# A change to a kernel

A Trainium2 kernel in raw Bass. Each change is traced through the code before it is run; then its result is given, and at the end why.

## The inputs

From the reference program:

~~~python
kernel_name = 'mk_adaln_ffn_d1_seqx_r2_5ca7ce'
_drawn_inputs = setup_inputs
def setup_inputs(seed: int=0):
    np.random.seed(seed)
    _w = jnp.asarray
    def _rec_inputs():
        import jax
        import jax.numpy as jnp
        _rk = jax.random.key(seed)
        x = -7.109e-05 + 0.9999 * jax.random.normal(jax.random.fold_in(_rk, 1), (32, 128, 2048), jnp.float32)
        _lenS = 128 - jax.random.randint(jax.random.fold_in(_rk, 7), (32,), 0, max(1, 128 // 4) + 1, jnp.int32)
        _lenS2 = 128 - jax.random.randint(jax.random.fold_in(_rk, 8), (32,), 0, max(1, 128 // 4) + 1, jnp.int32)
        itok_B_0_30 = jax.random.randint(jax.random.fold_in(_rk, 11), (32,), 0, 31, jnp.int32)
        return (x, itok_B_0_30)
    x, itok_B_0_30 = _rec_inputs()
    def _L0_cond_setup():
        import jax, jax.numpy as jnp
        import numpy as np
        B, C, D, T, S = (64, 128, 128, 2048, 32)
        key = jax.random.key(seed)
        k1, k2, k3 = jax.random.split(key, 3)
        x = jax.random.normal(k1, (B, C, T), dtype=jnp.float32)
        subjects = jax.random.randint(k2, (B,), 0, S, dtype=jnp.int64)
        weights = jax.random.normal(k3, (S, C, D), dtype=jnp.float32) * (1.0 / np.sqrt(C))
        return {'x': x, 'subjects': subjects, 'weights': weights}
    _L0_cond_all = _L0_cond_setup()
    _L0_cond_in = {k: v for k, v in _L0_cond_all.items() if k in ('weights',)}
    del _L0_cond_all
    def _L0_ffn_setup():
        import jax, jax.numpy as jnp
        import numpy as np
        BATCH, TOK, DIM, OUT = (4, 1024, 2048, 2048)
        E, R, TOP_K = (8, 16, 2)
        SCALING = 16.0 / R
        key = jax.random.key(seed)
        ks = jax.random.split(key, 6)
        return {'x': jax.random.normal(ks[0], (BATCH, TOK, DIM), dtype=jnp.float32), 'W_base': jax.random.normal(ks[1], (OUT, DIM), dtype=jnp.float32) / np.sqrt(DIM), 'b_base': jax.random.normal(ks[2], (OUT,), dtype=jnp.float32) * 0.01, 'W_gate': jax.random.normal(ks[3], (E, DIM), dtype=jnp.float32) * 0.01, 'A': jax.random.normal(ks[4], (E, R, DIM), dtype=jnp.float32) / np.sqrt(DIM), 'B': jax.random.normal(ks[5], (OUT, OUT // OUT * R * 0 + R), dtype=jnp.float32)[None].repeat(E, 0) * 0.0 + jax.random.normal(ks[5], (E, OUT, R), dtype=jnp.float32) * 0.02}
    _L0_ffn_all = _L0_ffn_setup()
    _L0_ffn_in = {k: v for k, v in _L0_ffn_all.items() if k in ('W_base', 'b_base', 'W_gate', 'A', 'B')}
    del _L0_ffn_all
    return {'x': x, 'itok_B_0_30': itok_B_0_30, 'L0_cond_weights': _L0_cond_in['weights'], 'L0_ffn_W_base': _L0_ffn_in['W_base'], 'L0_ffn_b_base': _L0_ffn_in['b_base'], 'L0_ffn_W_gate': _L0_ffn_in['W_gate'], 'L0_ffn_A': _L0_ffn_in['A'], 'L0_ffn_B': _L0_ffn_in['B']}
def setup_inputs(seed=0):
    import zlib
    import numpy as np
    out = dict(_drawn_inputs(seed))
    spreads = {}
    factors = {'L0_ffn_b_base': 8.0}
    for name, (base, spread) in spreads.items():
        noise = np.random.default_rng([zlib.crc32(name.encode()), seed]).standard_normal(out[name].shape)
        drawn = base * np.exp(spread * noise) if base else spread * noise
        out[name] = jnp.asarray(drawn.astype(out[name].dtype))
    for name, factor in factors.items():
        out[name] = (out[name] * factor).astype(out[name].dtype)
    return out
~~~

## The kernel

This version passes the check below. Parts that the changes do not touch are left out, as marked.

~~~python
from contextlib import ExitStack
import concourse.bass as bass
from concourse import mybir
P = 128
NB = 32
T = 2048
O = 2048
KC = T // P
OC = 512
NOC = O // OC
E, R = 8, 16
ER = E * R
HW = ER + E
GK = OC // P
NG = KC // GK
NW = O // P
# ... lines 17 to 24 left out
F32 = mybir.dt.float32
BF16 = mybir.dt.bfloat16
F16 = mybir.dt.float16
U32 = mybir.dt.uint32
# ... lines 29 to 40 stand in the diff
    return b * NG + (SPLIT_W + NG * NW - NG)
def adaln_ffn_kernel(nc, x, idx, w_cond, w_base, b_base, w_gate, a_lora, b_lora, out):
    with ExitStack() as ctx:
        def sb(name, shape, dt=F32):
            return ctx.enter_context(nc.sbuf_tensor(name, shape, dt))
        def bank(name):
            return ctx.enter_context(nc.psum_tensor(name, [P, OC], F32))
        def sem(name):
            return ctx.enter_context(nc.semaphore(name))
        WT = sb("WT", [P, 2, KC, O], F16)
        AT = sb("AT", [P, 2, KC, HW], F16)
        BT = sb("BT", [P, 2, O], F16)
        inv_w = sb("inv_w", [P, O], BF16)
        inv_ag = sb("inv_ag", [P, HW])
        inv_b = sb("inv_b", [P, ER])
        bias = sb("bias", [P, O])
        X = [sb("x_even", [P, T]), sb("x_odd", [P, T])]
        XP = sb("x_parts", [P, 2, T], F16)
        Y = sb("y_parts", [P, 2, KC, P], F16)
        WC = sb("w_cond", [P, P])
        WCP = sb("w_cond_parts", [P, 2, P], F16)
        spare = sb("spare", [P, T])
        scaled_acc = sb("scaled_acc", [P, OC])
        h = sb("h", [P, HW])
        hw = sb("hw", [P, E, R])
        hwT = sb("hwT", [P, 2, P], F16)
        diag = sb("diag", [P, 2, 2, P])
        ident = sb("ident", [P, P])
        ones = sb("ones", [P, P])
        iota_m8 = sb("iota_m8", [P, E])
        idx_sb = sb("idx", [1, NB], I32)
        amax = sb("amax", [P, 2])
        wait_taker = sb("wait_taker", [P, 2])
        amax_all = sb("amax_all", [P, 2])
        clamped = sb("clamped", [P, 2])
        pow2 = sb("pow2", [P, 2])
# ... lines 77 to 86 stand in the diff
        exps = sb("exps", [P, E])
        exp_sum = sb("exp_sum", [P, 1])
        found = sb("found", [P, E])
        first = sb("first", [P, 1])
        pick1 = sb("pick1", [P, E])
# ... lines 92 to 103 left out
        hw_scale = sb("hw_scale", [P, 1])
        hw_inv = sb("hw_inv", [P, 1])
        acc = [bank("acc0"), bank("acc1")]
        delta = [bank("delta0"), bank("delta1")]
# ... lines 108 to 124 stand in the diff
        pool_chain = sem("pool_chain")
        amax_ready = sem("amax_ready")
        amax_shared = sem("amax_shared")
        xw_scale_ready = sem("xw_scale_ready")
# ... lines 129 to 136 stand in the diff
        small_filled = sem("small_filled")
        small_hi = sem("small_hi")
        small_emptied = sem("small_emptied")
        b_reordered = sem("b_reordered")
        bt_copied = sem("bt_copied")
        bt_hi = sem("bt_hi")
        bt_parts = sem("bt_parts")
        h_ready = sem("h_ready")
        shifted_ready = sem("shifted_ready")
        exps_ready = sem("exps_ready")
        hw_ready = sem("hw_ready")
        hwT_filled = sem("hwT_filled")
        hwT_hi = sem("hwT_hi")
        hwT_ready = sem("hwT_ready")
        acc_done = sem("acc_done")
        acc_read = sem("acc_read")
        finished = sem("finished")
        dve_chain = sem("dve_chain")
        rows_w = w_base.rearrange("(n p) t -> n p t", p=P)
        a_rows = a_lora.rearrange("e r t -> (e r) t")
        b_rows = b_lora.rearrange("e (p j) r -> p e (j r)", p=P)
# ... lines 158 to 164 stand in the diff
        @block.sync
        def _(sp):
            def load_xw(b, par):
                load_x(b, par)
                load_w(b)
            def load_x(b, par):
                sp.dma_start(X[par][:, :], x[bass.ds(b, 1)].rearrange("a p t -> p (a t)")).then_inc(x_in[par], 16)
            def load_w(b):
                row = sp.value_load(idx_sb[0:1, bass.ds(b, 1)], min_val=0, max_val=w_cond.shape[0] - 1)
                if not (isinstance(b, int) and b == 0):
                    sp.wait_ge(xw_parts, b)
                sp.dma_start(WC[:, :], w_cond[bass.ds(row, 1)].rearrange("a c d -> c (a d)")).then_inc(w_in, 16)
            def store(b, par):
                for oc in range(NOC):
                    sp.wait_ge(finished, b * NOC + (oc + 1))
                    sp.dma_start(out[bass.ds(b, 1), :, oc * OC:(oc + 1) * OC].rearrange("a p t -> p (a t)"),
# ... lines 181 to 201 stand in the diff
                    sp.dma_start(stage[s], rows_w[bass.ds(q * 4 + s, 1)].rearrange("a p t -> p (a t)")
# ... lines 203 to 211 stand in the diff
            with sp.Fori(0, (NB - 4) // 2) as i:
                for b, par, n in ((i * 2 + 1, 1, i), (i * 2 + 2, 0, i + 1)):
                    store(b, par)
                    sp.wait_ge(out_done[par], (n + 1) * (16 * NOC))
                    load_xw(b + 2, par)
            store(NB - 3, 1)
            sp.wait_ge(out_done[1], 16 * NOC * (NB // 2 - 1))
# ... lines 219 to 221 left out
            for par in range(2):
                sp.wait_ge(out_done[par], 16 * NOC * NB // 2)
        @block.gpsimd
        def _(pool):
            nc.gpsimd.memset(ident[:, :], 0.0).then_inc(pool_chain, 1)
            pool.wait_ge(pool_chain, 1)
            nc.gpsimd.affine_select(out=ident[:, :], in_=ident[:, :], compare_op=ALU.not_equal, fill=1.0, base=0,
                                    pattern=[[-1, P]], channel_multiplier=1).then_inc(consts, 1)
# ... lines 230 to 249 stand in the diff
                    pool.wait_ge(xw_parts, b + 1)
                    add_bias(par)
        @block.scalar
        def _(act):
            def split_x_hi(b, par):
                act.wait_ge(xw_scale_ready, b + 1)
                nc.scalar.activation(XP[:, 0, :], X[par][:, :], ACT.Copy, scale=xw_scale[:, 0:1])
                nc.scalar.activation(WCP[:, 0, :], WC[:, :], ACT.Copy, scale=xw_scale[:, 1:2]).then_inc(xw_hi, 1)
            def split_y_hi(group, banks, j):
                act.wait_ge(tr_filled, group + j + 1)
# ... lines 260 to 270 stand in the diff
            def split_w_hi(r, group):
                for j in range(NG):
                    act.wait_ge(tr_filled, group + j + 1)
                    nc.scalar.activation(WT[:, 0, GK * j:GK * (j + 1), bass.ds(r * P, P)],
                                         chunks(ring, j), ACT.Copy).then_inc(tr_hi, 1)
            def exp_row(b):
                act.wait_ge(shifted_ready, b + 1)
# ... lines 278 to 332 stand in the diff
                exp_row(b)
                split_hwT_hi(b)
                split_x_hi(b + 1, 1 - par)
                for j in range(NG):
# ... lines 337 to 343 left out
        def _(dve):
            chain = {"base": 0, "n": 0}
            def link(ins):
                chain["n"] += 1
                ins.then_inc(dve_chain, 1)
                dve.wait_ge(dve_chain, chain["base"] + chain["n"])
            def power_of_two(dst, src, clamped):
                link(nc.vector.tensor_scalar(clamped, src, TINY, None, ALU.max))
                link(nc.vector.tensor_scalar(dst.bitcast(U32), clamped.bitcast(U32), EXP_MASK, None, ALU.bitwise_and))
            def find_x_maxima(b, par, n):
                dve.wait_ge(x_in[par], 16 * (n + 1))
                nc.vector.tensor_reduce(amax[:, 0:1], X[par][:, :], AX_X, ALU.max, apply_absolute_value=True)
                dve.wait_ge(w_in, 16 * (b + 1))
                nc.vector.tensor_reduce(amax[:, 1:2], WC[:, :], AX_X, ALU.max,
                                        apply_absolute_value=True).then_inc(amax_ready, 1)
            def scale_x(b, par):
                dve.wait_ge(amax_shared, b + 1)
                power_of_two(pow2[:, :], amax_all[:, :], clamped[:, :])
                link(nc.vector.reciprocal(rpow2[:, :], pow2[:, :]))
                nc.vector.tensor_scalar(xw_scale[:, :], rpow2[:, :], TOP, None, ALU.mult).then_inc(xw_scale_ready, 1)
                link(nc.vector.scalar_tensor_tensor(out=y_inv[:, par:par + 1], in0=pow2[:, 0:1], scalar=Y_UNIT,
                                                    in1=pow2[:, 1:2], op0=ALU.mult, op1=ALU.mult))
            def split_x_lo(b, par):
                dve.wait_ge(xw_hi, b + 1)
                nc.vector.scalar_tensor_tensor(out=XP[:, 1, :], in0=X[par][:, :], scalar=xw_scale[:, 0:1],
                                               in1=XP[:, 0, :], op0=ALU.mult, op1=ALU.subtract)
                nc.vector.scalar_tensor_tensor(out=WCP[:, 1, :], in0=WC[:, :], scalar=xw_scale[:, 1:2],
                                               in1=WCP[:, 0, :], op0=ALU.mult, op1=ALU.subtract).then_inc(xw_parts, 1)
            def split_lo(hi, dst, dst_hi, src, down=1.0):
                dve.wait_ge(tr_hi, hi + 1)
                nc.vector.scalar_tensor_tensor(out=dst, in0=src, scalar=down, in1=dst_hi,
                                               op0=ALU.mult, op1=ALU.subtract).then_inc(tr_emptied, 1)
            def split_y_lo(hi, banks, j):
                ks = slice(GK * j, GK * (j + 1))
                split_lo(hi + j, Y[:, 1, ks, :], Y[:, 0, ks, :], chunks(banks, j), Y_DOWN)
# ... lines 379 to 387 stand in the diff
                if scale_dst is None:
                    nc.vector.tensor_scalar(diag[0:p, parity, 0, :], ident[0:p, :], row_rpow2[0:p, :], TOP,
                                            ALU.mult, ALU.mult)
                else:
# ... lines 392 to 397 stand in the diff
                                                    in1=inv_ag[:, :], op0=ALU.mult, op1=ALU.mult))
                link(nc.vector.tensor_reduce(neg_max[:, :], h[:, ER:HW], AX_X, ALU.max, negate=True))
                nc.vector.tensor_scalar(shifted[:, :], h[:, ER:HW], neg_max[:, :], None,
                                        ALU.add).then_inc(shifted_ready, 1)
# ... lines 402 to 426 left out
                link(nc.vector.tensor_reduce(hw_max[:, :], hw_flat, AX_X, ALU.max, apply_absolute_value=True))
                power_of_two(hw_pow2[:, :], hw_max[:, :], hw_clamped[:, :])
                link(nc.vector.reciprocal(hw_rpow2[:, :], hw_pow2[:, :]))
                nc.vector.tensor_scalar(hw_inv[:, :], hw_pow2[:, :], 1.0 / TOP, None, ALU.mult)
# ... lines 431 to 491 stand in the diff
                chain["base"], chain["n"] = q * (4 * per_block) + (start - 8 * per_block), 0
# ... lines 493 to 505 stand in the diff
            def period(b, par, n):
                routing(b, par)
                split_hwT_lo(b)
# ... lines 509 to 515 stand in the diff
                    split_y_lo(split_y(b + 1), tr, j)
                finish(b, par, NOC - 1, (NOC - 1) % 2)
            start, per_row = chain["base"] + chain["n"], 26
            with dve.Fori(0, (NB - 2) // 2) as i:
                for k, (b, par, n) in enumerate(((i * 2 + 1, 1, i + 1), (i * 2 + 2, 0, i + 1))):
                    chain["base"], chain["n"] = i * (2 * per_row) + (start + k * per_row), 0
                    period(b, par, n)
                    assert chain["n"] == per_row, chain["n"]
# ... lines 524 to 530 stand in the diff
        def _(pe):
            def three(dst, lhs, rhs, start, stop):
                nc.tensor.matmul(dst, lhs[0], rhs[0], start=start, stop=False)
                nc.tensor.matmul(dst, lhs[0], rhs[1], start=False, stop=False)
                return nc.tensor.matmul(dst, lhs[1], rhs[0], start=False, stop=stop)
            def cond_group(emptied, banks, j):
                if emptied is not None:
                    pe.wait_ge(tr_emptied, emptied)
                for c in range(GK):
                    ks = slice((GK * j + c) * P, (GK * j + c + 1) * P)
                    mm = three(banks[j % len(banks)][:, c * P:(c + 1) * P], [XP[:, s, ks] for s in range(2)],
                               [WCP[:, s, :] for s in range(2)], True, True)
                mm.then_inc(tr_filled, 1)
            def lora_features(b, splits):
                for j in range(NG):
                    pe.wait_ge(tr_emptied, splits + (j + 1))
                    for k in range(GK * j, GK * (j + 1)):
                        mm = three(h_ps[:, 0:HW], [Y[:, s, k, :] for s in range(2)], [AT[:, s, k, :] for s in range(2)],
                                   k == 0, k == KC - 1)
                mm.then_inc(h_ready, 1)
            def base_step(oc, half, k):
                cols = bass.ds(oc * OC, OC)
                three(acc[half][:, :], [Y[:, s, k, :] for s in range(2)], [WT[:, s, k, cols] for s in range(2)],
                      k == 0, k == KC - 1)
            def delta_step(oc, half):
                cols = bass.ds(oc * OC, OC)
                three(delta[half][:, :], [hwT[:, s, :] for s in range(2)], [BT[:, s, cols] for s in range(2)],
# ... lines 558 to 564 stand in the diff
                if emptied is not None:
# ... lines 566 to 630 stand in the diff
                for oc in range(NOC):
                    pe.wait_ge(acc_read, b * NOC + (oc - 1))
                    for k in range(KC):
                        base_step(oc, oc % 2, k)
                        if oc == 1 and k == GK - 1:
                            pe.wait_ge(hwT_ready, b + 1)
# ... lines 637 to 662 left out
    for i, (shape, dtype) in enumerate(_OUTS):
# ... lines 664 to 669 left out
~~~

## The check

Each version is built for the chip and then run in the instruction-level simulator with its race detector on. The run must end, and the outputs must be finite and agree with the reference within bounds. A version can fail by a data race, a semaphore race, a deadlock, NaN or inf, wrong values, a read of memory that it has not written, or a refusal by the build. The simulator fills memory that was never written with NaN and refuses most reads of bytes that still belong to an earlier tile.

## Change 1, to the kernel above

~~~diff
--- before.py
+++ after.py
@@ -29,12 +29,14 @@
 I32 = mybir.dt.int32
 AX_X = mybir.AxisListType.X
 RMAX = bass.bass_isa.ReduceOp.max
-GROUP_A = NG
-GROUP_B = 2 * NG
+GROUP_W0, GROUP_Y0, GROUP_A, GROUP_B = range(0, 4 * NG, NG)
 GROUP_W = 3 * NG
+SPLIT_W0, SPLIT_Y0, SPLIT_A = range(0, 3 * NG, NG)
 SPLIT_W = 2 * NG
-FILL_A, FILL_G, FILL_GT, FILL_W, FILL_B = range(5)
-ROWS_A, ROWS_G, ROWS_W, ROWS_B = range(4)
+FILL_W0, FILL_A, FILL_G, FILL_GT, FILL_W1, FILL_B = range(6)
+FILL_W = 4
+ROWS_W0, ROWS_A, ROWS_G, ROWS_W1, ROWS_B = range(5)
+ROWS_W = 3
 def group_y(b):
     return b * NG + (GROUP_W + NG * NW - NG)
 def split_y(b):
@@ -77,10 +79,11 @@
         rpow2 = sb("rpow2", [P, 2])
         xw_scale = sb("xw_scale", [P, 2])
         y_inv = sb("y_inv", [P, 2])
-        row_sum = sb("row_sum", [P, 2])
+        row_sum = sb("row_sum", [P, 4])
         row_clamped = sb("row_clamped", [P, 1])
         row_pow2 = sb("row_pow2", [P, 1])
         row_rpow2 = sb("row_rpow2", [P, 1])
+        row_scale = sb("row_scale", [P, 4])
         b_scale = sb("b_scale", [P, 1])
         neg_max = sb("neg_max", [P, 1])
         shifted = sb("shifted", [P, E])
@@ -108,17 +111,21 @@
         tr = [bank("tr0"), bank("tr1")]
         ring = tr + [acc[1], delta[1]]
         h_ps = bank("h_ps")
+        hwT_ps = h_ps[:, 2 * P:3 * P]
         small = bank("small")
         xp_f32 = XP[:, :, :].rearrange("p s t -> p (s t)").bitcast(F32)
-        stage = [X[1][:, :], bias[:, :], spare[:, :], xp_f32]
-        STAGE_A, STAGE_G, STAGE_B = range(3)
-        STAGE_BT = STAGE_B
-        b_by_column = WT[:, 1, KC - 2:KC, :].rearrange("p k o -> p (k o)").bitcast(F32)
-        discard = BT[:, 0, :]
+        stage = [X[1][:, :], xp_f32, bias[:, :], spare[:, :]]
+        STAGE_A, STAGE_B = 2, 3
+        gate_staged = BT[0:E, :, :].rearrange("p s o -> p (s o)").bitcast(F32)
+        b_by_column = WT[:, 1, 0:GK, O // 2:O].bitcast(F32)
+        b_transposed = WT[:, 0, 0:GK, O // 2:O].bitcast(F32)
+        discard_a = WT[:, 0, GK:2 * GK, O - OC:O]
+        discard_b = WT[:, 0, 2 * GK:3 * GK, O - OC:O]
         idx_in = sem("idx_in")
         x_in = [sem("x_even_in"), sem("x_odd_in")]
         w_in = sem("w_in")
         stage_in = [sem(f"stage{i}_in") for i in range(4)]
+        gate_in = sem("gate_in")
         bias_in = sem("bias_in")
         out_done = [sem("out_even_done"), sem("out_odd_done")]
         consts = sem("consts")
@@ -129,8 +136,10 @@
         xw_hi = sem("xw_hi")
         xw_parts = sem("xw_parts")
         bias_added = sem("bias_added")
+        row0_bias_added = sem("row0_bias_added")
         rows_summed = sem("rows_summed")
         rows_scale = sem("rows_scale")
+        block_scaled = sem("block_scaled")
         tr_filled = sem("tr_filled")
         tr_hi = sem("tr_hi")
         tr_emptied = sem("tr_emptied")
@@ -158,7 +167,6 @@
         bias_row = b_base.rearrange("(a o) -> a o", a=1).to_broadcast([P, O])
         NJ = O // P
         b_staged = stage[STAGE_B].rearrange("p (e j r) -> p e j r", e=E, j=NJ)
-        b_columns = b_by_column.rearrange("p (j e r) -> p e j r", e=E, j=NJ)
         def chunks(banks, j):
             return banks[j % len(banks)][:, :].rearrange("p (k n) -> p k n", k=GK)
         block = ctx.enter_context(nc.Block())
@@ -181,21 +189,18 @@
                                  X[par][:, oc * OC:(oc + 1) * OC]).then_inc(out_done[par], 16)
             sp.dma_start(idx_sb[:, :], idx.rearrange("(a b) -> a b", a=1)).then_inc(idx_in, 16)
             load_x(0, 0)
-            sp.dma_start(stage[STAGE_A], a_rows).then_inc(stage_in[STAGE_A], 16)
+            sp.dma_start(stage[0], rows_w[0]).then_inc(stage_in[0], 16)
             sp.wait_ge(idx_in, 16)
             load_w(0)
-            sp.dma_start(stage[STAGE_G][0:E, :], w_gate).then_inc(stage_in[STAGE_G], 16)
+            sp.dma_start(stage[STAGE_A], a_rows).then_inc(stage_in[STAGE_A], 16)
             sp.dma_start(stage[STAGE_B].rearrange("p (e n) -> p e n", e=E), b_rows).then_inc(stage_in[STAGE_B], 16)
-            for r in range(4):
-                if r == 0:
-                    sp.wait_ge(tr_filled, GROUP_A + NG)
-                elif r == 1:
-                    sp.wait_ge(small_filled, FILL_GT + 1)
-                elif r == 2:
-                    sp.wait_ge(bt_parts, 1)
-                else:
-                    sp.wait_ge(tr_filled, NG)
-                sp.dma_start(stage[r], rows_w[r]).then_inc(stage_in[r], 16)
+            sp.dma_start(gate_staged, w_gate).then_inc(gate_in, 16)
+            sp.wait_ge(tr_filled, GROUP_Y0 + NG)
+            sp.dma_start(stage[1], rows_w[1]).then_inc(stage_in[1], 16)
+            sp.wait_ge(tr_filled, GROUP_A + NG)
+            sp.dma_start(stage[2], rows_w[2]).then_inc(stage_in[2], 16)
+            sp.wait_ge(b_reordered, 1)
+            sp.dma_start(stage[3], rows_w[3]).then_inc(stage_in[3], 16)
             with sp.Fori(1, NW // 4) as q:
                 for s in range(4):
                     sp.wait_ge(tr_filled, q * (4 * NG) + (GROUP_W + NG * (s - 3)))
@@ -203,9 +208,9 @@
                                  ).then_inc(stage_in[s], 16)
             sp.wait_ge(tr_filled, GROUP_W + NG * (NW - 3))
             load_xw(1, 1)
-            sp.wait_ge(tr_filled, GROUP_W + NG * (NW - 2))
+            sp.wait_ge(tr_filled, GROUP_W + NG * (NW - 1))
             sp.dma_start(bias[:, :], bias_row).then_inc(bias_in, 16)
-            sp.wait_ge(bias_added, 1)
+            sp.wait_ge(row0_bias_added, 1)
             store(0, 0)
             sp.wait_ge(out_done[0], 16 * NOC)
             load_xw(2, 0)
@@ -230,20 +235,39 @@
             for e in range(E):
                 nc.gpsimd.memset(iota_m8[:, e:e + 1], float(e - E)).then_inc(consts, 1)
             nc.gpsimd.memset(ones[:, :], 1.0).then_inc(consts, 1)
+            def take_wait(waited_for):
+                nc.gpsimd.tensor_tensor(wait_taker[:, :], waited_for[:, 0:2], ones[:, 0:2], ALU.mult)
             def share_maxima(b):
                 pool.wait_ge(amax_ready, b + 1)
-                nc.gpsimd.tensor_tensor(wait_taker[:, :], amax[:, :], ones[:, 0:2], ALU.mult)
+                take_wait(amax)
                 nc.gpsimd.partition_all_reduce(amax_all[:, :], amax[:, :], P, RMAX).then_inc(amax_shared, 1)
-            def add_bias(par):
-                nc.gpsimd.tensor_tensor(X[par][:, :], X[par][:, :], bias[:, :], ALU.add).then_inc(bias_added, 1)
+            def add_bias(par, added=bias_added):
+                nc.gpsimd.tensor_tensor(X[par][:, :], X[par][:, :], bias[:, :], ALU.add).then_inc(added, 1)
+            def scale_block(r, s):
+                pool.wait_ge(rows_scale, r + (ROWS_W + 1))
+                take_wait(row_scale)
+                slot = (ROWS_W + s) % 4
+                nc.gpsimd.tensor_scalar(stage[s], stage[s], row_scale[:, slot:slot + 1], None,
+                                        ALU.mult).then_inc(block_scaled, 1)
             pool.wait_ge(consts, E + 2)
             share_maxima(0)
+            pool.wait_ge(stage_in[STAGE_B], 16)
+            for k in range(GK):
+                mm = nc.gpsimd.tensor_copy(
+                    b_by_column[:, k, :].rearrange("p (j e r) -> p e j r", j=NJ // GK, e=E),
+                    b_staged[:, :, k * (NJ // GK):(k + 1) * (NJ // GK), :])
+            mm.then_inc(b_reordered, 1)
+            scale_block(2, 2)
+            scale_block(3, 3)
+            with pool.Fori(1, NW // 4) as q:
+                for s in range(4):
+                    scale_block(q * 4 + s, s)
             share_maxima(1)
             pool.wait_ge(bias_in, 16)
-            pool.wait_ge(finished, NOC)
-            add_bias(0)
             pool.wait_ge(xw_parts, 2)
             add_bias(1)
+            pool.wait_ge(finished, NOC)
+            add_bias(0, row0_bias_added)
             with pool.Fori(0, (NB - 2) // 2) as i:
                 for b, par in ((i * 2 + 2, 0), (i * 2 + 3, 1)):
                     share_maxima(b)
@@ -260,11 +284,11 @@
                 nc.scalar.activation(Y[:, 0, GK * j:GK * (j + 1), :], chunks(banks, j),
                                      ACT.Copy, scale=Y_DOWN).then_inc(tr_hi, 1)
             def sum_rows(n, rows, junk):
-                p = rows.shape[0]
-                nc.scalar.activation(junk, rows, ACT.Abs, accum_out=row_sum[0:p, n % 2:n % 2 + 1]).then_inc(rows_summed, 1)
-            def sum_w_rows(r, s, loads, part):
+                slot = n % 4
+                nc.scalar.activation(junk, rows, ACT.Abs, accum_out=row_sum[:, slot:slot + 1]).then_inc(rows_summed, 1)
+            def sum_w_rows(n, r, s, loads, part):
                 act.wait_ge(stage_in[s], loads)
-                sum_rows(s + 1, stage[s].rearrange("p (k n) -> p k n", k=KC), WT[:, part, :, bass.ds(r * P, P)])
+                sum_rows(n, stage[s].rearrange("p (k n) -> p k n", k=KC), WT[:, part, :, bass.ds(r * P, P)])
             def copy_scales(fill, dst):
                 act.wait_ge(small_filled, fill + 1)
                 nc.scalar.copy(dst, small[:, 0:dst.shape[1]]).then_inc(small_emptied, 1)
@@ -278,55 +302,56 @@
                 nc.scalar.activation(exps[:, :], shifted[:, :], ACT.Exp, accum_out=exp_sum[:, :]).then_inc(exps_ready, 1)
             def split_hwT_hi(b):
                 act.wait_ge(hwT_filled, b + 1)
-                nc.scalar.activation(hwT[:, 0, :], small[:, 0:P], ACT.Copy).then_inc(hwT_hi, 1)
+                nc.scalar.activation(hwT[:, 0, :], hwT_ps, ACT.Copy).then_inc(hwT_hi, 1)
+            sum_w_rows(ROWS_W0, 0, 0, 16, 0)
+            split_x_hi(0, 0)
             act.wait_ge(stage_in[STAGE_A], 16)
-            sum_rows(ROWS_A, stage[STAGE_A], discard)
-            act.wait_ge(stage_in[STAGE_G], 16)
-            sum_rows(ROWS_G, stage[STAGE_G][0:E, :], BT[0:E, 1, :])
-            split_x_hi(0, 0)
-            act.wait_ge(stage_in[STAGE_B], 16)
-            nc.scalar.copy(b_columns, b_staged).then_inc(b_reordered, 1)
-            for j in range(NG):
-                split_y_hi(0, ring, j)
+            sum_rows(ROWS_A, stage[STAGE_A].rearrange("p (k n) -> p k n", k=GK), discard_a)
+            copy_scales(FILL_W0, inv_w[:, 0:P])
+            split_w_hi(0, GROUP_W0)
+            for j in range(NG):
+                split_y_hi(GROUP_Y0, ring, j)
             copy_scales(FILL_A, inv_ag[:, 0:ER])
             for j in range(NG):
                 act.wait_ge(tr_filled, GROUP_A + j + 1)
                 nc.scalar.activation(AT[:, 0, GK * j:GK * (j + 1), 0:ER], chunks(ring, j), ACT.Copy).then_inc(tr_hi, 1)
             copy_scales(FILL_G, inv_ag[:, ER:HW])
+            sum_w_rows(ROWS_W1, 1, 1, 16, 0)
             act.wait_ge(small_filled, FILL_GT + 1)
             nc.scalar.activation(AT[:, 0, :, ER:HW], small[:, 0:KC * E].rearrange("p (k e) -> p k e", k=KC),
                                  ACT.Copy).then_inc(small_hi, 1)
-            sum_w_rows(0, 0, 32, 0)
-            bt_cols = stage[STAGE_BT].rearrange("q (p j) -> q j p", j=NJ)
+            bt_cols = b_transposed.rearrange("q k (p j) -> q j k p", j=NJ)
             for j in range(NG):
                 act.wait_ge(tr_filled, GROUP_B + j + 1)
-                nc.scalar.copy(bt_cols[:, GK * j:GK * (j + 1), :], chunks(ring, j)).then_inc(bt_copied, 1)
+                nc.scalar.copy(bt_cols[:, GK * j:GK * (j + 1), :, :],
+                               chunks(ring, j).rearrange("q c (k p) -> q c k p", k=GK)).then_inc(bt_copied, 1)
             act.wait_ge(bt_copied, NG)
-            act.wait_ge(rows_summed, ROWS_W + 1)
-            sum_rows(ROWS_B, stage[STAGE_BT], discard)
-            copy_scales(FILL_W, inv_w[:, 0:P])
-            split_w_hi(0, GROUP_W)
-            sum_w_rows(1, 1, 32, 0)
-            act.wait_ge(rows_scale, ROWS_B + 1)
-            nc.scalar.activation(BT[:, 0, :], stage[STAGE_BT], ACT.Copy, scale=b_scale[:, 0:1]).then_inc(bt_hi, 1)
+            sum_rows(ROWS_B, b_transposed, discard_b)
+            copy_scales(FILL_W1, inv_w[:, P:2 * P])
+            sum_w_rows(ROWS_W + 2, 2, 2, 32, 0)
+            split_w_hi(1, GROUP_W + NG)
             copy_scales(FILL_B, inv_b[:, :])
+            sum_w_rows(ROWS_W + 3, 3, 3, 32, 0)
             exp_row(0)
-            copy_scales(FILL_W + 1 + 1, inv_w[:, P:2 * P])
-            sum_w_rows(2, 2, 32, 0)
-            split_w_hi(1, GROUP_W + NG)
-            split_hwT_hi(0)
-            copy_scales(FILL_W + 1 + 2, inv_w[:, 2 * P:3 * P])
-            sum_w_rows(3, 3, 16, 0)
-            split_w_hi(2, GROUP_W + NG * 2)
-            with act.Fori(1, NW // 4) as q:
+            def w_blocks(q, first=False):
                 for s in range(4):
                     r = q * 4 + s
-                    sum_w_rows(r, s, (q + (2 if s < 3 else 1)) * 16, 1)
-                    copy_scales(r + FILL_W, inv_w[:, bass.ds((r - 1) * P, P)])
-                    split_w_hi(r - 1, r * NG + (GROUP_W - NG))
-            copy_scales(FILL_W + NW, inv_w[:, O - P:O])
-            split_w_hi(NW - 1, GROUP_W + NG * (NW - 1))
-            split_x_hi(1, 1)
+                    sum_w_rows(ROWS_W + s, r, s, (q + (1 if s < 2 else 2)) * 16, 1)
+                    copy_scales(r + (FILL_W - 2), inv_w[:, bass.ds((r - 2) * P, P)])
+                    split_w_hi(r - 2, r * NG + (GROUP_W - 2 * NG))
+                    if first and s == 0:
+                        act.wait_ge(rows_scale, ROWS_B + 1)
+                        nc.scalar.activation(BT[:, 0, :].rearrange("p (k n) -> p k n", k=GK), b_transposed, ACT.Copy,
+                                             scale=b_scale[:, 0:1]).then_inc(bt_hi, 1)
+                        split_hwT_hi(0)
+            w_blocks(1, first=True)
+            with act.Fori(2, NW // 4) as q:
+                w_blocks(q)
+            for r in (NW - 2, NW - 1):
+                copy_scales(FILL_W + r, inv_w[:, r * P:(r + 1) * P])
+                if r == NW - 1:
+                    split_x_hi(1, 1)
+                split_w_hi(r, GROUP_W + NG * r)
             for j in range(NG):
                 split_y_hi(group_y(1), tr, j)
             def period(b, par):
@@ -379,9 +404,11 @@
             def split_w_lo(r, hi, j):
                     ks = slice(GK * j, GK * (j + 1))
                     split_lo(hi + j, WT[:, 1, ks, bass.ds(r * P, P)], WT[:, 0, ks, bass.ds(r * P, P)], chunks(ring, j))
-            def scale_of_rows(n, parity, before, p=P, scale_dst=None):
-                dve.wait_ge(rows_summed, n + 1)
-                power_of_two(row_pow2[0:p, :], row_sum[0:p, parity:parity + 1], row_clamped[0:p, :])
+            def scale_of_rows(n, summed, before, p=P, scale_dst=None):
+                slot, parity = n % 4, n % 2
+                if summed is not None:
+                    dve.wait_ge(rows_summed, summed)
+                power_of_two(row_pow2[0:p, :], row_sum[0:p, slot:slot + 1], row_clamped[0:p, :])
                 link(nc.vector.reciprocal(row_rpow2[0:p, :], row_pow2[0:p, :]))
                 for used, count in before:
                     dve.wait_ge(used, count)
@@ -392,6 +419,9 @@
                     nc.vector.tensor_scalar(scale_dst, row_rpow2[0:p, :], TOP, None, ALU.mult)
                 nc.vector.tensor_scalar(diag[0:p, parity, 1, :], ident[0:p, :], row_pow2[0:p, :], 1.0 / TOP,
                                         ALU.mult, ALU.mult).then_inc(rows_scale, 1)
+            def scale_of_w_rows(r, s, before):
+                slot = (ROWS_W + s) % 4
+                scale_of_rows(ROWS_W + s, r + ROWS_W, before, scale_dst=row_scale[:, slot:slot + 1])
             def routing(b, par):
                 dve.wait_ge(h_ready, b + 1)
                 link(nc.vector.scalar_tensor_tensor(out=h[:, :], in0=h_ps[:, 0:HW], scalar=y_inv[:, par:par + 1],
@@ -431,61 +461,71 @@
                 nc.vector.tensor_scalar(hw_flat, hw_flat, hw_rpow2[:, :], TOP, ALU.mult, ALU.mult).then_inc(hw_ready, 1)
             def split_hwT_lo(b):
                 dve.wait_ge(hwT_hi, b + 1)
-                nc.vector.scalar_tensor_tensor(out=hwT[:, 1, :], in0=small[:, 0:P], scalar=1.0, in1=hwT[:, 0, :],
+                nc.vector.scalar_tensor_tensor(out=hwT[:, 1, :], in0=hwT_ps, scalar=1.0, in1=hwT[:, 0, :],
                                                op0=ALU.mult, op1=ALU.subtract).then_inc(hwT_ready, 1)
-            def finish(b, par, oc, half):
-                cols = bass.ds(oc * OC, OC)
+            def finish_base(b, par, oc, half):
                 if not (isinstance(b, int) and b == 0):
                     dve.wait_ge(finished, b * NOC + oc)
                 dve.wait_ge(acc_done, b * NOC + oc + 1)
                 nc.vector.scalar_tensor_tensor(out=scaled_acc[:, :], in0=acc[half][:, :], scalar=y_inv[:, par:par + 1],
-                                               in1=inv_w[:, cols], op0=ALU.mult, op1=ALU.mult)
+                                               in1=inv_w[:, bass.ds(oc * OC, OC)], op0=ALU.mult, op1=ALU.mult)
+            def finish_delta(b, par, oc, half):
+                cols = bass.ds(oc * OC, OC)
                 nc.vector.scalar_tensor_tensor(out=X[par][:, cols], in0=delta[half][:, :], scalar=hw_inv[:, :],
                                                in1=X[par][:, cols], op0=ALU.mult, op1=ALU.add).then_inc(acc_read, 1)
                 dve.wait_ge(acc_read, b * NOC + oc + 1)
                 nc.vector.tensor_tensor(X[par][:, cols], X[par][:, cols], scaled_acc[:, :], ALU.add).then_inc(finished, 1)
+            def finish(b, par, oc, half):
+                finish_base(b, par, oc, half)
+                finish_delta(b, par, oc, half)
             find_x_maxima(0, 0, 0)
             dve.wait_ge(consts, E + 2)
             scale_x(0, 0)
-            scale_of_rows(ROWS_A, 0, [])
+            scale_of_rows(ROWS_W0, 1, [])
             split_x_lo(0, 0)
-            scale_of_rows(ROWS_G, 1, [], E)
-            for j in range(NG):
-                split_y_lo(0, ring, j)
+            scale_of_rows(ROWS_A, 2, [])
+            dve.wait_ge(gate_in, 16)
+            link(nc.vector.tensor_reduce(row_sum[0:E, ROWS_G:ROWS_G + 1], gate_staged, AX_X, ALU.max,
+                                         apply_absolute_value=True))
+            scale_of_rows(ROWS_G, None, [(tr_filled, GROUP_W0 + NG)], E)
+            for j in range(NG):
+                split_w_lo(0, SPLIT_W0, j)
+            for j in range(NG):
+                split_y_lo(SPLIT_Y0, ring, j)
             for j in range(NG):
                 ks = slice(GK * j, GK * (j + 1))
-                split_lo(NG + j, AT[:, 1, ks, 0:ER], AT[:, 0, ks, 0:ER], chunks(ring, j))
+                split_lo(SPLIT_A + j, AT[:, 1, ks, 0:ER], AT[:, 0, ks, 0:ER], chunks(ring, j))
+            scale_of_rows(ROWS_W1, 3, [(tr_filled, GROUP_A + NG)])
             dve.wait_ge(small_hi, 1)
             nc.vector.scalar_tensor_tensor(out=AT[:, 1, :, ER:HW],
                                            in0=small[:, 0:KC * E].rearrange("p (k e) -> p k e", k=KC), scalar=1.0,
                                            in1=AT[:, 0, :, ER:HW], op0=ALU.mult,
                                            op1=ALU.subtract).then_inc(small_emptied, 1)
-            scale_of_rows(ROWS_W, 0, [(tr_filled, GROUP_A + NG)])
-            scale_of_rows(ROWS_B, 1, [(small_filled, FILL_GT + 1)], scale_dst=b_scale[:, :])
-            for j in range(NG):
-                split_w_lo(0, SPLIT_W, j)
-            scale_of_rows(ROWS_B + 1, 0, [(tr_filled, GROUP_W + NG)])
-            dve.wait_ge(bt_hi, 1)
-            nc.vector.scalar_tensor_tensor(out=BT[:, 1, :], in0=stage[STAGE_BT], scalar=b_scale[:, :],
-                                           in1=BT[:, 0, :], op0=ALU.mult, op1=ALU.subtract).then_inc(bt_parts, 1)
+            scale_of_rows(ROWS_B, 4, [(small_filled, FILL_GT + 1)], scale_dst=b_scale[:, :])
+            scale_of_w_rows(2, 2, [(tr_filled, GROUP_W + 2 * NG)])
+            for j in range(NG):
+                split_w_lo(1, SPLIT_W + NG, j)
+            scale_of_w_rows(3, 3, [(small_filled, FILL_B + 1)])
             dve.wait_ge(small_emptied, FILL_B + 1)
             routing(0, 0)
-            for j in range(NG):
-                split_w_lo(1, SPLIT_W + NG, j)
-            scale_of_rows(ROWS_B + 2, 1, [(small_filled, FILL_B + 1)])
-            split_hwT_lo(0)
-            scale_of_rows(ROWS_B + 3, 0, [(tr_filled, GROUP_W + NG * 2)])
-            for j in range(NG):
-                split_w_lo(2, SPLIT_W + NG * 2, j)
             def w_blocks(q, first=False):
                 for s in range(4):
                     r = q * 4 + s
-                    scale_of_rows(r + ROWS_B, (s + 1) % 2, [(tr_filled, r * NG + (GROUP_W - NG))])
+                    scale_of_w_rows(r, s, [(small_filled, r + (FILL_W - 1))])
                     for j in range(NG):
-                        split_w_lo(r - 1, r * NG + (SPLIT_W - NG), j)
-                        if s == 0 and j == 0 and not first:
-                            dve.wait_ge(small_emptied, q * 4 + (FILL_W + 1 - 4))
-                            finish(0, 0, q - 2, 0)
+                        split_w_lo(r - 2, r * NG + (SPLIT_W - 2 * NG), j)
+                        if s == 1 and j == 0 and not first:
+                            dve.wait_ge(small_emptied, q * 4 + (FILL_W - 4))
+                            finish_base(0, 0, q - 2, 0)
+                    if s == 1 and not first:
+                        finish_delta(0, 0, q - 2, 0)
+                    if s == 0 and first:
+                        dve.wait_ge(bt_hi, 1)
+                        nc.vector.scalar_tensor_tensor(out=BT[:, 1, :].rearrange("p (k n) -> p k n", k=GK),
+                                                       in0=b_transposed, scalar=b_scale[:, :],
+                                                       in1=BT[:, 0, :].rearrange("p (k n) -> p k n", k=GK),
+                                                       op0=ALU.mult, op1=ALU.subtract).then_inc(bt_parts, 1)
+                        split_hwT_lo(0)
             w_blocks(1, first=True)
             start, per_block = chain["n"], 3
             with dve.Fori(2, NW // 4) as q:
@@ -493,13 +533,15 @@
                 w_blocks(q)
                 assert chain["n"] == 4 * per_block, chain["n"]
             chain["base"], chain["n"] = start + (NW - 8) * per_block, 0
+            find_x_maxima(1, 1, 0)
+            for j in range(NG):
+                split_w_lo(NW - 2, SPLIT_W + NG * (NW - 2), j)
+            scale_x(1, 1)
             for j in range(NG):
                 split_w_lo(NW - 1, SPLIT_W + NG * (NW - 1), j)
-            dve.wait_ge(small_emptied, FILL_W + 1 + NW)
+            split_x_lo(1, 1)
+            dve.wait_ge(small_emptied, FILL_W + NW)
             finish(0, 0, NOC - 2, 0)
-            find_x_maxima(1, 1, 0)
-            scale_x(1, 1)
-            split_x_lo(1, 1)
             for j in range(NG):
                 split_y_lo(split_y(1), tr, j)
             finish(0, 0, NOC - 1, 1)
@@ -509,7 +551,7 @@
                 find_x_maxima(b + 1, 1 - par, n)
                 scale_x(b + 1, 1 - par)
                 split_x_lo(b + 1, 1 - par)
-                dve.wait_ge(bias_added, b + 1)
+                dve.wait_ge(bias_added, b)
                 for oc in range(NOC - 1):
                     finish(b, par, oc, oc % 2)
                 for j in range(NG):
@@ -524,7 +566,7 @@
             chain["base"], chain["n"] = start + (NB - 2) * per_row, 0
             routing(NB - 1, 1)
             split_hwT_lo(NB - 1)
-            dve.wait_ge(bias_added, NB)
+            dve.wait_ge(bias_added, NB - 1)
             for oc in range(NOC):
                 finish(NB - 1, 1, oc, oc % 2)
         @block.tensor
@@ -558,7 +600,7 @@
                       True, True).then_inc(acc_done, 1)
             def transpose_hw(b):
                 pe.wait_ge(hw_ready, b + 1)
-                nc.tensor.transpose(small[:, 0:P], hw[:, :, :].rearrange("p e r -> p (e r)"),
+                nc.tensor.transpose(hwT_ps, hw[:, :, :].rearrange("p e r -> p (e r)"),
                                     ident[:, :]).then_inc(hwT_filled, 1)
             def spread_scales(parity, ready, emptied, p=P):
                 pe.wait_ge(rows_scale, ready)
@@ -566,65 +608,74 @@
                     pe.wait_ge(small_emptied, emptied)
                 nc.tensor.matmul(small[:, 0:p], ones[0:p, :], diag[0:p, parity, 1, 0:p],
                                  start=True, stop=True).then_inc(small_filled, 1)
-            def transpose_group(rows, parity, used, j):
+            def transpose_group(chunk, parity, used, j):
                 pe.wait_ge(*used)
                 for c in range(GK):
                     dst = ring[j][:, c * P:(c + 1) * P]
-                    chunk = rows[:, (GK * j + c) * P:(GK * j + c + 1) * P]
                     if parity is None:
-                        mm = nc.tensor.transpose(dst, chunk, ident[:, :])
+                        mm = nc.tensor.transpose(dst, chunk(j, c), ident[:, :])
                     else:
-                        mm = nc.tensor.matmul(dst, chunk, diag[:, parity, 0, :], start=True, stop=True)
+                        mm = nc.tensor.matmul(dst, chunk(j, c), diag[:, parity, 0, :], start=True, stop=True)
                 mm.then_inc(tr_filled, 1)
+            def staged(buffer):
+                return lambda j, c: buffer[:, (GK * j + c) * P:(GK * j + c + 1) * P]
+            pe.wait_ge(consts, E + 2)
+            spread_scales(ROWS_W0 % 2, ROWS_W0 + 1, None)
+            for j in range(NG):
+                transpose_group(staged(stage[0]), ROWS_W0 % 2, (rows_scale, ROWS_W0 + 1), j)
             pe.wait_ge(xw_parts, 1)
             for j in range(NG):
-                cond_group(None, ring, j)
-            pe.wait_ge(consts, E + 2)
-            spread_scales(0, ROWS_A + 1, None)
-            for j in range(NG):
-                transpose_group(stage[STAGE_A], 0, (tr_emptied, j + 1), j)
-            spread_scales(1, ROWS_G + 1, FILL_A + 1, E)
+                cond_group(SPLIT_W0 + j + 1, ring, j)
+            spread_scales(ROWS_A % 2, ROWS_A + 1, FILL_W0 + 1)
+            for j in range(NG):
+                transpose_group(staged(stage[STAGE_A]), ROWS_A % 2, (tr_emptied, SPLIT_Y0 + j + 1), j)
+            spread_scales(ROWS_G % 2, ROWS_G + 1, FILL_A + 1, E)
             pe.wait_ge(small_emptied, FILL_G + 1)
             for k in range(KC):
-                mm = nc.tensor.matmul(small[:, k * E:(k + 1) * E], stage[STAGE_G][0:E, k * P:(k + 1) * P],
-                                      diag[0:E, 1, 0, 0:E], start=True, stop=True)
+                mm = nc.tensor.matmul(small[:, k * E:(k + 1) * E], gate_staged[:, k * P:(k + 1) * P],
+                                      diag[0:E, ROWS_G % 2, 0, 0:E], start=True, stop=True)
             mm.then_inc(small_filled, 1)
             pe.wait_ge(b_reordered, 1)
             for j in range(NG):
-                transpose_group(b_by_column, None, (tr_emptied, NG + j + 1), j)
-            spread_scales(0, ROWS_W + 1, FILL_GT + 1)
-            for j in range(NG):
-                transpose_group(stage[0], 0, (bt_copied, j + 1), j)
-            lora_features(0, 0)
-            spread_scales(1, ROWS_B + 1, FILL_W + 1)
-            for r in range(1, 4):
-                if r == 2:
-                    pe.wait_ge(small_emptied, FILL_W + 2 + 1)
-                    transpose_hw(0)
-                    pe.wait_ge(hwT_ready, 1)
-                spread_scales((r + 1) % 2, ROWS_B + r + 1, FILL_W + 1 + r)
+                transpose_group(lambda j, c: b_by_column[:, j, c * P:(c + 1) * P], None,
+                                (tr_emptied, SPLIT_A + j + 1), j)
+            pe.wait_ge(small_emptied, FILL_GT + 1)
+            lora_features(0, SPLIT_Y0)
+            spread_scales(ROWS_W1 % 2, ROWS_W1 + 1, None)
+            for j in range(NG):
+                transpose_group(staged(stage[1]), ROWS_W1 % 2, (bt_copied, j + 1), j)
+            spread_scales(ROWS_B % 2, ROWS_B + 1, FILL_W1 + 1)
+            def w_block(r, s, between=lambda j: None):
+                spread_scales((ROWS_W + s) % 2, r + (ROWS_W + 1), r + FILL_W)
+                pe.wait_ge(block_scaled, r - 1)
                 for j in range(NG):
-                    transpose_group(stage[r], (r + 1) % 2, (tr_emptied, SPLIT_W + NG * (r - 1) + j + 1), j)
+                    transpose_group(staged(stage[s]), None, (tr_emptied, r * NG + (SPLIT_W - NG + j + 1)), j)
+                    between(j)
+            w_block(2, 2)
+            w_block(3, 3)
             beside = {(s, j): [] for s in range(4) for j in range(NG)}
             for k, slot in zip(range(KC), [(0, 1)] + [(s, j) for s in range(4) for j in range(NG)][1:]):
                 beside[slot].append(k)
-            with pe.Fori(1, NW // 4) as q:
+            def w_blocks(q, first=False):
                 for s in range(4):
-                    spread_scales((s + 1) % 2, q * 4 + (ROWS_B + s + 1), q * 4 + (FILL_W + 1 + s))
-                    for j in range(NG):
-                        transpose_group(stage[s], (s + 1) % 2,
-                                        (tr_emptied, q * (4 * NG) + (SPLIT_W + NG * (s - 1) + j + 1)), j)
-                        for k in beside[s, j]:
-                            base_step(q - 1, 0, k)
+                    w_block(q * 4 + s, s, lambda j: [base_step(q - 1, 0, k) for k in beside[s, j]])
+                    if first and s == 0:
+                        transpose_hw(0)
+                if first:
+                    pe.wait_ge(hwT_ready, 1)
+                    pe.wait_ge(bt_parts, 1)
                 delta_step(q - 1, 0)
+            w_blocks(1, first=True)
+            with pe.Fori(2, NW // 4) as q:
+                w_blocks(q)
             pe.wait_ge(tr_emptied, SPLIT_W + NG * NW)
-            pe.wait_ge(small_emptied, FILL_W + 1 + NW)
+            uses = {6: 0, 9: 1, 12: 2, 15: 3}
             for k in range(KC):
                 base_step(NOC - 1, 1, k)
-                if k in (9, 11, 13, 15):
-                    if k == 9:
+                if k in uses:
+                    if k == 6:
                         pe.wait_ge(xw_parts, 2)
-                    cond_group(split_y(1) + (k - 9) // 2 - 1, tr, (k - 9) // 2)
+                    cond_group(split_y(1) + uses[k] - 1, tr, uses[k])
             delta_step(NOC - 1, 1)
             def period(b, last=False):
                 lora_features(b, split_y(b))
~~~

### Trace

1. Hunks in order.
- Constants: new group, split, fill and row numbering. GROUP_W0, Y0, A, B = 0, 4, 8, 12; GROUP_W = 12; SPLIT_W = 8; FILL_W = 4; ROWS_W0, A, G, W1, B = 0..4; ROWS_W = 3.
- Buffers: `row_sum` widened to 4 columns, new `row_scale` [P, 4].
- Aliases: `hwT_ps` in bank h_ps, `stage` reordered, B staging and discards moved into WT, gate staged in BT.
- Semaphores: `gate_in`, `row0_bias_added`, `block_scaled`.
- SP: block 0 loaded first, other waits changed.
- Pool: `take_wait`, B reorder, `scale_block`, bias order.
- ACT: row sums in four slots, W splitting two blocks behind.
- DVE: `scale_of_w_rows`, gate maximum, split `finish`.
- PE: blocks from 2 on are plainly transposed after Pool scales them.

2. Fill counts. `small_filled`: W0 1, A 2, G 3, GT 4, W1 5, B 6, block 2 gives 7, block r gives r+5. ACT `copy_scales(r + (FILL_W - 2), ...)` for block r-2 waits for r+3, which is (r-2)+5. PE `spread_scales(..., r + FILL_W)` asks r+4 emptied, all fills before block r. These agree.

3. Row counts. `rows_summed`: W0 1, A 2, W1 3, B 4, block 2 gives 5, block r gives r+3; DVE waits for `r + ROWS_W`. `rows_scale`: W0 1, A 2, G 3, W1 4, B 5, block r gives r+4; Pool and PE wait for `r + (ROWS_W + 1)`. `block_scaled`: block 2 gives 1, block r gives r-1, and PE waits for `r - 1`. All agree.

4. Does `row_sum` see a slot rewritten too early? Slots: W0 0, A 1, G 2, W1 3, B 0, block 2 1, block 3 2, block 4 3, block 5 0. ACT's B sum follows GROUP_B transposes, which sit behind PE waits on DVE's later rows_scale. No early rewrite.

5. `diag` reuse. From block 4 on, block r uses parity (3+s)%2, the same as block r-2, and DVE waits `small_filled` r+3, the spread of block r-2; block 3 (parity 0) waits `small_filled` 6, the spread of B. Block 2 (parity 1) waits tr_filled 20, the end of block 1. Part 0 is not written when `scale_dst` is given. Ordered.

6. Stage reloads in SP. Block 5 waits tr_filled 16+12-8 = 20, block 1 done at 20; block 6 waits 24, block 2 done at 24. Bias waits 12+4·15 = 72, block 14 done at 72. These close.

7. Does PE overwrite acc[0] while DVE still reads it? In trip q, PE starts base step k=0 at slot (0,1), after tr_emptied r·4+8-4+2; for r=8 that is 38, block 7's chunk 1. DVE runs split(7, 0), then `finish_base`, then split(7, 1). The read therefore precedes that increment on the same queue, which the Trainium skill gives as strict FIFO for VectorE. The delta read comes before PE's `delta_step` at the end of the trip.

8. `hwT_ps` is columns 256..383 of h_ps. DVE `routing` reads h_ps before `hw_ready`; PE transposes after it. The next `lora_features` waits for split-Y emptying, which DVE does after `split_hwT_lo`. No collision appears in the printed lines.

9. WT overlays. `b_by_column` is part 1, k 0..3, columns 1024 up; `b_transposed` is part 0, same rows. Block 8 is the first to touch those columns, in trip 2, after PE waited `bt_parts` in trip 1. The discards lie at k 4..11, apart from both.

10. Now `take_wait`, which did not exist before for this buffer:
`nc.gpsimd.tensor_tensor(wait_taker[:, :], waited_for[:, 0:2], ones[:, 0:2], ALU.mult)`, called as `take_wait(row_scale)`. It always reads columns 0 and 1 of a four-column buffer. Who writes columns 0 and 1 before the first call?

11. The only writer of `row_scale` is `scale_of_w_rows` via `scale_dst=row_scale[:, slot:slot + 1]`, slot = (3+s)%4. Block 2 (s=2): slot 1. Block 3: slot 2. Block 4 (s=0): slot 3. Block 5 (s=1): slot 0. `scale_of_rows(ROWS_W1, 3, ...)` passes no `scale_dst`, and ROWS_B passes `b_scale`. Column 0 is thus first written for block 5, when rows_scale goes to 9.

12. The first call is `scale_block(2, 2)`, after rows_scale >= 6. Can DVE have reached block 5 first? Its scale waits rows_summed 8, ACT's sum of block 5. ACT does that after `split_hwT_hi(0)`, which waits for `transpose_hw(0)`, which PE issues after `w_block(4, 0)`, which waits block_scaled 3, that is `scale_block(4)`. So the Pool calls for blocks 2, 3 and 4 all read column 0 before its first write, on every schedule. Could a memset cover it? The printed Pool start-up sets `ident`, `iota_m8` and `ones` only, and no printed line writes `row_scale` otherwise. The read meets never-written bytes, filled with NaN; NaN·1 goes to `wait_taker`, which nothing printed reads, so the outputs themselves would not carry it.

13. A second fault with the same line: does DVE's later write of slot 0 or 1 race Pool's two-column read? Block 6 writes slot 1 after small_filled 9 (spread of block 4) and rows_summed 9. Pool's `scale_block(5)` read is needed only by PE's `w_block(5)`. Nothing printed orders the two. The same holds for block 9 against `scale_block(8)`. That is a data race, but it comes after the read of step 12.

14. Remaining: bias. Row 0 counts on `row0_bias_added`; row b waits `bias_added` b; Pool adds row 1 first, after `xw_parts` 2. DVE's row 1 needs 1. It closes. The B copy on Pool writes 4·512 fp32 per partition; shapes p e j r match on both sides, SBUF only.

15. Weighing: the counts, banks and overlays hold. The read of `row_scale[:, 0:1]` before any write is certain and comes early, before the first possible race on the same buffer. The forecast is a refusal for reading memory never written; a NaN report for `wait_taker` is the nearest alternative, then the race.

Verdict before the run: it reads memory that it has not written, or goes out of bounds (chance of passing: 10 in 100).

### Result

The version read memory that it had not written, or went out of bounds.

~~~text
RuntimeError: Attempt to read data for sbuf tensor row_scale (id: 41) accessed memory that's partially uninitialized
~~~

## Trying a fix

Steps 10 to 12 already found it: the `row_scale` of the message is read through `waited_for[:, 0:2]`, whose column 0 is first written for block 5. Reading only the block's own slot also removes step 13's race. The patch also moves `transpose_hw(0)`, whose place would deadlock block 4.

~~~diff
--- before.py
+++ after.py
@@ -237,8 +237,9 @@
             nc.gpsimd.memset(ones[:, :], 1.0).then_inc(consts, 1)
             def take_wait(waited_for):
-                nc.gpsimd.tensor_tensor(wait_taker[:, :], waited_for[:, 0:2], ones[:, 0:2], ALU.mult)
+                n = waited_for.shape[1]
+                nc.gpsimd.tensor_tensor(wait_taker[:, 0:n], waited_for, ones[:, 0:n], ALU.mult)
             def share_maxima(b):
                 pool.wait_ge(amax_ready, b + 1)
-                take_wait(amax)
+                take_wait(amax[:, :])
                 nc.gpsimd.partition_all_reduce(amax_all[:, :], amax[:, :], P, RMAX).then_inc(amax_shared, 1)
             def add_bias(par, added=bias_added):
@@ -246,6 +247,6 @@
             def scale_block(r, s):
                 pool.wait_ge(rows_scale, r + (ROWS_W + 1))
-                take_wait(row_scale)
                 slot = (ROWS_W + s) % 4
+                take_wait(row_scale[:, slot:slot + 1])
                 nc.gpsimd.tensor_scalar(stage[s], stage[s], row_scale[:, slot:slot + 1], None,
                                         ALU.mult).then_inc(block_scaled, 1)
@@ -659,7 +660,7 @@
             def w_blocks(q, first=False):
                 for s in range(4):
-                    w_block(q * 4 + s, s, lambda j: [base_step(q - 1, 0, k) for k in beside[s, j]])
                     if first and s == 0:
                         transpose_hw(0)
+                    w_block(q * 4 + s, s, lambda j: [base_step(q - 1, 0, k) for k in beside[s, j]])
                 if first:
                     pe.wait_ge(hwT_ready, 1)
~~~

Each slot is written before its `rows_scale` count, and rewritten only after a later `block_scaled` lets PE go on. Block 4's spread needs `small_emptied` 8, but ACT empties block 3 only after `split_hwT_hi(0)`, so the transpose must come first; its `hw_ready` needs nothing from block 4. No count changes. A further hidden race in the overlaid buffers or in left-out lines is the main risk, so a pass is likely but not certain. Chance of passing: 68 in 100.

The patched version failed with a data race.

~~~text
RaceCondition: Single-core race (core 0)
WRITE(wait_taker) without proper synchronization with prior op WRITE(wait_taker) which is Pool instruction #25, but this WRITE is only synchronized with Pool instructions through #23.
Prior Instruction I-383 :  PL TensorTensor wait:S[rows_scale]>=6 out=[dt.float32@wait_taker_set:[[2, 128], [1, 1]]] in=[dt.float32@row_scale_set+1:[[4, 128], [1, 1]], dt.float32@ones_set:[[128, 128], [1, 1]]] op=AluOpType.mult 
Current Instruction I-386 :  PL TensorTensor wait:S[rows_scale]>=7 out=[dt.float32@wait_taker_set:[[2, 128], [1, 1]]] in=[dt.float32@row_scale_set+2:[[4, 128], [1, 1]], dt.float32@ones_set:[[128, 128], [1, 1]]] op=AluOpType.mult 
~~~

### A second try, on top of the first

The run shows that the first fault is gone and another one, which it hid, now shows; the cause given was right. Instructions I-383 and I-386 are the `take_wait` of block 2 (`rows_scale`>=6) and of block 3 (>=7). Both write column 0 of `wait_taker`. The earlier is Pool instruction #25, and the later one is ordered only behind #23. `rows_scale` 7 comes from DVE, which waits for row sums and `FILL_B`, and nothing of block 2 on Pool. So change 1's back-to-back calls overwrite one buffer without an order. The final block's call before `share_maxima(1)` lacks a direct one too. A repair must make Pool wait for its own preceding block. A wait for `block_scaled` at `r - 1`, after the multiply that increments it, covers all these calls.

~~~diff
--- before.py
+++ after.py
@@ -251,4 +251,5 @@
                 nc.gpsimd.tensor_scalar(stage[s], stage[s], row_scale[:, slot:slot + 1], None,
                                         ALU.mult).then_inc(block_scaled, 1)
+                pool.wait_ge(block_scaled, r - 1)
             pool.wait_ge(consts, E + 2)
             share_maxima(0)
~~~

Block 2 raises `block_scaled` to 1 and block r to r-1, so each wait is met by the instruction just before it and cannot deadlock. The multiply follows its `take_wait` on the same queue, so the next write of `wait_taker` is ordered behind both. No count changes. What remains is the part of the run not yet reached: `transpose_hw(0)` in its new place, the overlays in `WT`, the later blocks and the left-out lines. Chance of passing: 66 in 100.

The patched version passed the check.

The run confirms the whole patched version, which was not run on a chip. The added `block_scaled` wait cures the overwrite of `wait_taker`; it waits for the multiply too, which is more than the overwrite needs. The second try says that a repair "must" make Pool wait for its own preceding block, and that is too strict: a wider `wait_taker`, with a column for each slot and two more for `amax`, would also keep the back-to-back calls apart. Every part of the change is kept. The new place of `transpose_hw(0)` is not proven on its own, since no run tested that hunk alone and the deadlock itself was never run.

## Why change 1 failed

The rule on unwritten bytes is the checker's. Before the change `take_wait`'s work had one source, `amax`, whose two columns DVE fills before `amax_ready`. For this read only the checker objects: no printed line reads `wait_taker`, so garbage there reaches no output.

The second fault the runs showed is two writes of one buffer with no order between them. The race detector wants a semaphore path or an explicit drain even between Pool instructions, and the Trainium skill, under "GPSIMD Engine Reference", says that consecutive Pool instructions are no barrier between Q7 cores. Earlier calls had a path: DVE gives the next `amax_ready` only after it has waited for the previous `amax_shared`. On a chip this overwrite too would reach no output.

The moved transpose removes a third fault, a deadlock (not run): a wait must not depend on work queued behind it, and `w_block(4, 0)` stood before the transpose that ACT needed. A chip would hang on it.

The trace in hindsight. The forecast was right, by the true cause: steps 10 to 12 decided it. Step 15 is false in "the counts, banks and overlays hold": `w_block(4, 0)` stops at its spread, and beyond that it waits for `tr_emptied` 16 + 8 - 4 + 1 = 21, block 3's chunk 0, while ACT stands in `split_hwT_hi(0)` before splitting block 3. That is a deadlock, reached after the bad read (not run); step 12 walked this chain and left out both waits.

Step 9 has one order wrong, harmlessly: block 8's row sum already writes its junk into part 1 of those columns before PE has finished trip 1, since `w_block(7, 3)` needs block 6's splits, which ACT makes after that sum. `b_by_column` was read by the GROUP_B transposes before then, and only `b_transposed` in part 0 needs a later order.

Step 13's race on `row_scale` lies beyond the deadlock, since block 6's sum sits behind the stuck ACT; the patched version has neither. The trace asked who writes `row_scale` again, but not who writes `wait_taker` again, and that race was the next to show. The last run settles the outputs: the patched version agrees with the reference within bounds.

To carry over. When a helper that reads a fixed slice is handed a wider buffer filled one column at a time, list which columns are written before the first call, and check that each call's own output is ordered after the previous call's. When work is moved between pipelined blocks, follow every wait of the engine it waits for, the emptied-bank counts included.
